# A change to a kernel

A Trainium2 kernel in Tile. Each change is traced through the code before it is run; then its result is given, and at the end why.

## The kernel

This version passes the check below. Parts that the changes do not touch are left out, as marked.

~~~python
import math
from collections import deque
from contextlib import ExitStack
import concourse.bass as bass
import concourse.tile as tile
from concourse import mybir
from concourse.bass import ds
from concourse.masks import make_identity
from concourse._compat import with_exitstack
F32 = mybir.dt.float32
BF16 = mybir.dt.bfloat16
F32R = mybir.dt.float32r
I32 = mybir.dt.int32
I16 = mybir.dt.int16
AF = mybir.ActivationFunctionType
OP = mybir.AluOpType
AX = mybir.AxisListType
SP = mybir.EngineType.SP
PSUM = bass.MemoryType.PSUM
DRAM = bass.MemoryType.DRAM
P = 128
SB = 8
GROUPS = ((0, 8), (8, 8), (16, 6), (22, 6), (28, 6))
K = 34
CAP = P * K
W, T = 8, 3
WCAP = P * T
WSEG = 160
WSTEP = 32
# ... lines 30 to 35 stand in the diff
STEEP = 2.0 ** 60
SPREAD = 60.0
SLOPE = 0.2
EPS = 1e-5
@with_exitstack
def gnn_kernel(ctx: ExitStack, tc: tile.TileContext, x, src, dst, attr4, attr8,
# ... lines 42 to 44 left out
    N, D = x.shape
    E = src.shape[0]
    NB = -(-N // P)
    FULL = N // P
    REST = N - FULL * P
    HD = W1.shape[1]
    H1, DH = al1.shape
    HID, MUL = Wtp.shape[1], Wtp.shape[2]
    NRAD = attr8.shape[1]
    NCHUNK = E // (GP * GK)
    assert NCHUNK * GP * GK == E and E >= CAP and E % (GP * SEG) == 0
    assert D == P and D == 4 * MUL and 2 * HID == P
    ROWT = E // GP
    NPR = (SB + 1) // 2
    WB = P // W
    NSW = NB * WB
    NC = -(-NSW // P)
    NKEY = NB * W
    NQ = 4
    QN = P // NQ
    assert WB % (2 * NQ) == 0
    NROW = (E - WCAP) // WSTEP + 1
    assert NB % HS == 0 and ROWT % WSEG == 0 and REST and HD == P // 2 and (E - WCAP) % WSTEP == 0
# ... lines 68 to 80 stand in the diff
    make_identity(nc, ident)
    slot = const.tile([P, P], F32, name="slot")
    nc.gpsimd.iota(slot, pattern=[[1, P]], base=0, channel_multiplier=0,
                   allow_small_or_imprecise_dtypes=True)
    starts = const.tile([P, NB + 1], F32, name="starts")
# ... lines 86 to 93 left out
    own_w = const.tile([P, NC], F32, name="own_w")
    nc.gpsimd.iota(own_w, pattern=[[W * P, NC]], base=0, channel_multiplier=W,
                   allow_small_or_imprecise_dtypes=True)
    slot_b = const.tile([P, P], BF16, name="slot_b")
    nc.vector.tensor_copy(slot_b, slot)
    ones = const.tile([P, 1], F32, name="ones")
# ... lines 100 to 121 stand in the diff
    both = []
    for name, v in (("di", dst), ("si", src)):
        t = find.tile([GP, ROWT + WCAP], I32, name=name)
        nc.vector.memset(t[:, ROWT:], NB * P)
        rows = v.rearrange("(p t) -> p t", p=GP)
# ... lines 127 to 144 left out
    over = const.tile([1, NB], F32, name="over")
    falls_at_all = const.tile([1, NB], F32, name="falls_at_all")
    n_edges = const.tile([1, NB], F32, name="n_edges")
    wfirst = const.tile([P, NC], I32, name="wfirst")
    runs = dram.tile([NROW, 2, WCAP], I16, name="runs")
    di = both[1]
    nc.vector.tensor_copy(df, di[:, :ROWT + 1])
    falls = find.tile([GP, ROWT], F32, tag="row", name="falls")
    nc.vector.tensor_tensor(falls, df[:, :ROWT], df[:, 1:], op=OP.is_gt)
    fall = find.tile([GP, 1], F32, name="fall")
    nc.vector.tensor_reduce(fall, falls, axis=AX.X, op=OP.max)
# ... lines 156 to 160 left out
    nc.vector.tensor_reduce(nbelow, below, axis=AX.X, op=OP.add)
    ps = small()
# ... lines 163 to 171 left out
        in_offset=bass.IndirectOffsetOnAxis(ap=seg_i[:, 0:1], axis=0))
# ... lines 173 to 188 left out
    nc.vector.tensor_sub(over, ends[:, 0, 1:], first)
    nc.vector.tensor_scalar(over, over, float(CAP), None, op0=OP.is_gt)
    nc.vector.tensor_scalar(falls_at_all, ends[:, 1, :NB], 0.5, None, op0=OP.is_gt)
    nc.vector.tensor_tensor(over, over, falls_at_all, op=OP.max)
# ... lines 193 to 200 stand in the diff
    low = find.tile([GP, ROWT], BF16, name="low")
    nc.vector.tensor_copy(low, low_i)
# ... lines 203 to 209 stand in the diff
        ends = [(GP - 1) * i // n, (GP - 1) * (i + 1) // n]
        for p0, p1, m in [(*ends, per)] + [(GP - 1, GP, NROW - (GP - 1) * per)] * (i == n - 1):
            a = raws[j][p0:p1, :]
            nc.scalar.dma_start(
                runs[p0 * per:p0 * per + (p1 - p0) * m, j, :].rearrange("(p r) t -> p r t", r=m),
# ... lines 215 to 222 left out
    def load_window(b):
        r = window_start(b)
        nc.sync.dma_start(srcw[:, b, :], src[ds(r, CAP)].rearrange("(p k) -> p k", p=P))
        raw_dst[b] = work.tile([P, K], I32, name="dsti", bufs=AHEAD)
        nc.sync.dma_start(raw_dst[b], dst[ds(r, CAP)].rearrange("(p k) -> p k", p=P))
    def shift_window(b):
        nc.vector.tensor_scalar(dstw[:, b, :], raw_dst.pop(b), -float(b * P), None, op0=OP.add)
    def norm_coefs(pool, b0=0, n=NB):
        mv = pool.tile([P, n, 2], F32, name=f"mv{n}")
        for j in range(n):
            st = work.tile([P, 6], F32, name="bnst")
            nc.vector.bn_stats(st, xt[:, b0 + j, :])
            nc.vector.bn_aggr(mv[:, j, :], st)
        sd = pool.tile([P, n], F32, name=f"sd{n}")
        nc.scalar.activation(sd, mv[:, :, 1], AF.Sqrt, bias=eps)
        scale = pool.tile([P, n], F32, name=f"scale{n}")
        nc.vector.reciprocal(scale, sd)
        bias = pool.tile([P, n], F32, name=f"bias{n}")
        nc.vector.scalar_tensor_tensor(bias, mv[:, :, 0], -1.0, scale, op0=OP.mult, op1=OP.mult)
        return scale, bias
    def transposed(srcs, rows, evict):
        ps = bank().rearrange("p (j c) -> p j c", j=4)
        for j, s in enumerate(srcs):
            nc.tensor.transpose(ps[:rows, j, :], s, ident)
        t = work.tile([P, 4, P], F32, name="transp")
        evict(t[:rows, :len(srcs), :], ps[:rows, :len(srcs), :])
        return t
    def gather(G, table, idx, n):
        for c in range(n):
            nc.gpsimd.indirect_dma_start(
                out=G[:, c, :], out_offset=None, in_=table,
                in_offset=bass.IndirectOffsetOnAxis(ap=idx[:, c:c + 1], axis=0))
    def one_hot(dl, n, exact=True):
# ... lines 256 to 265 left out
    def split3(pool, out, x, shape):
        r = pool.tile(shape, F32, name="rest")
        nc.vector.tensor_copy(out[..., 0], x)
        nc.vector.tensor_tensor(r, x, out[..., 0], op=OP.subtract)
        nc.vector.tensor_copy(out[..., 1], r)
        nc.vector.tensor_tensor(out[..., 2], r, out[..., 1], op=OP.subtract)
    def node_hot(b):
        t = aw.tile([P, CAP], BF16, name="oht")
        nc.sync.dma_start(t, dlow[ds(window_start(b), CAP)].partition_broadcast(P))
        nc.vector.tensor_scalar(t, t, own, None, op0=OP.is_equal)
# ... lines 276 to 282 stand in the diff
        nc.vector.tensor_reduce(w[:, :n, :], pe[:, :n * 6 * H].rearrange("p (c j s) -> p c j s", c=n, s=3),
                                axis=AX.X, op=OP.add)
        nc.vector.tensor_tensor(w[:, :n, :], w[:, :n, :], G[:, :n, HD + H:], op=OP.mult)
        m = aw.tile([P, SB, HD + H], F32, name=f"msg{H}")
        nc.vector.tensor_tensor(m[:, :n, HD:], w[:, :n, :H], w[:, :n, H:], op=OP.max)
        nc.vector.tensor_tensor(
            m[:, :n, :HD].rearrange("p c (h d) -> p c h d", h=H),
            G[:, :n, :HD].rearrange("p c (h d) -> p c h d", h=H),
            m[:, :n, HD:][:, :, :, None].to_broadcast([P, n, H, HD // H]), op=OP.mult)
        ms = aw.tile([P, SB, 2, HD + H], F32R, name="halves")
        halve([ms[:, :n, j, :] for j in range(2)], m[:, :n, :])
        for c in range(n):
            nc.tensor.matmul(acc, oh[:, c, :], ms[:, c].rearrange("e s f -> e (s f)"),
# ... lines 296 to 302 stand in the diff
        nc.scalar.copy(oht[:, :n, :], pt[:, :n, :])
        pe = small()
        for c in range(n):
            nc.tensor.matmul(pe[:, c * 2 * H:(c + 1) * 2 * H], oht[:, c, :], erc, start=True, stop=True)
# ... lines 307 to 318 left out
        for c in range(n):
            nc.tensor.matmul(acc, oh[:, c, :], m[:, c, :], start=start and c == 0, stop=stop and c == n - 1)
    def node_max(G, dl, n, H, most):
        oh = one_hot(dl, n, False)
        for c in range(n):
            v = gen.tile([P, H, P], F32, name=f"v{H}")
# ... lines 325 to 331 stand in the diff
            nc.vector.tensor_reduce(mx, pv[:, :H, :], axis=AX.X, op=OP.max)
            nc.vector.tensor_tensor(most, most, mx, op=OP.max)
    def load_chunk(i):
        si = work.tile([P, GK], I32, name="si")
        di = work.tile([P, GK], I32, name="dgi")
        nc.vector.memset(si, 0)
        nc.vector.memset(di, NB * P)
        nc.sync.dma_start(si[:GP, :], src[ds(i * (GP * GK), GP * GK)].rearrange("(p k) -> p k", p=GP))
        nc.sync.dma_start(di[:GP, :], dst[ds(i * (GP * GK), GP * GK)].rearrange("(p k) -> p k", p=GP))
        return si, di
    def flag_of(ap):
        return nc.values_load(ap, min_val=0, max_val=1,
                              skip_runtime_bounds_check_because="flags are 0 or 1")
    def widely(pool, el):
        ext = pool.tile([P, 2], F32, name="ext")
        nc.vector.tensor_reduce(ext[:, 0:1], el, axis=AX.XY, op=OP.max)
        nc.vector.tensor_reduce(ext[:, 1:2], el, axis=AX.XY, op=OP.min)
        nc.vector.tensor_scalar(ext[:, 1:2], ext[:, 1:2], -1.0, None, op0=OP.mult)
        ps = small()
        nc.tensor.transpose(ps[:2, :P], ext, ident)
        far = pool.tile([2, 1], F32, name="far")
        nc.vector.tensor_reduce(far, ps[:2, :P], axis=AX.X, op=OP.max)
        pb = small()
        nc.tensor.matmul(pb[:1, :2], far, ident[:2, :2], start=True, stop=True)
        wide = pool.tile([1, 1], F32, name="wide")
        nc.vector.tensor_reduce(wide, pb[:1, :2], axis=AX.X, op=OP.max)
        nc.vector.tensor_scalar(wide, wide, SPREAD, None, op0=OP.is_gt)
        return wide
    def node_factors(out, er, H):
        nc.vector.tensor_scalar(out[..., :H], er, 0.0, 1.0 - SLOPE, op0=OP.min, op1=OP.mult)
        nc.vector.tensor_scalar(out[..., H:], er, 0.0, SLOPE - 1.0, op0=OP.max, op1=OP.mult)
        nc.scalar.activation(out, out, AF.Exp)
# ... lines 364 to 367 left out
        base = pool.tile([P, 1], F32, name="base")
        def chunk(i, s0, si, di):
            dl = work.tile([P, GK], F32, name="dl")
            nc.vector.tensor_scalar(dl, di, base, None, op0=OP.subtract)
            for s in range(0, GK, GSB):
                G = gath.tile([P, GSB, R], F32, tag="Gg", name="Gg", bufs=2)
# ... lines 374 to 390 left out
                        acc = ps_acc.tile([P, HD + H], F32, tag="acc", name="accg")
# ... lines 392 to 396 left out
    def flags(pool, *why):
        flag = pool.tile([1, NB + 1], F32, name="flag")
        nc.vector.tensor_copy(flag[:, :NB], why[0])
        for w in why[1:]:
            nc.vector.tensor_tensor(flag[:, :NB], flag[:, :NB], w, op=OP.max)
        nc.vector.tensor_reduce(flag[:, NB:], flag[:, :NB], axis=AX.X, op=OP.max)
        flag_i = pool.tile([1, NB + 1], I32, name="flag_i")
        nc.vector.tensor_copy(flag_i, flag)
        return flag_i[:, :NB], flag_i[:, NB:]
# ... lines 406 to 413 left out
    def rows_of(table, b0, n):
        return table[b0 * P:(b0 + n) * P, :].rearrange("(b p) f -> p b f", p=P)
    ext1 = const.tile([D, HD + 2 * H1], F32, name="ext1")
    w1t = transposed([w1_sb], HD, nc.vector.tensor_copy)
    ps = small()
# ... lines 419 to 425 left out
    ps = small()
# ... lines 427 to 429 left out
    R1, R2 = HD + 3 * H1, HD + 1
    C2 = 3 * R2 + 1
    table1 = dram.tile([NB * P, R1], F32, name="table1")
    table2 = dram.tile([NB * P, R2], F32, name="table2")
    table3 = dram.tile([NB * P, D], F32, name="table3")
    counts = [dram.tile([NQ, P, NB * QN], BF16, name=f"counts{b}") for b in range(NB)]
    rhs2d = dram.tile([P, NB, 2, C2], BF16, name="rhs2d")
    er2 = mid.tile([P, NB, 1], F32, name="er2")
    el2 = mid.tile([P, NB, 1], F32, name="el2")
    sel2 = mid.tile([P, NB, 1], F32, name="sel2")
    pq2 = mid.tile([P, NB, 2], F32, name="pq2")
    slot_k = pool.tile([P, NKEY], BF16, name="slot_k")
    nc.gpsimd.iota(slot_k, pattern=[[1, NKEY]], base=-(NKEY // 2), channel_multiplier=0,
# ... lines 443 to 475 stand in the diff
                   allow_small_or_imprecise_dtypes=True)
    NS = ROWT // WSEG
    wbelow = find.tile([GP, NC * P], F32, name="wbelow")
    ps = small()
    for c in range(NC):
        cs = slice(c * P, (c + 1) * P)
# ... lines 482 to 499 left out
    nc.vector.tensor_reduce(wfound, wpart, axis=AX.X, op=OP.add)
    nc.vector.scalar_tensor_tensor(wfound, wseg, float(WSEG), wfound, op0=OP.mult, op1=OP.add)
# ... lines 502 to 506 left out
    nc.scalar.dma_start(b1_sb, bass.AP(tensor=b1.tensor, offset=b1.offset, ap=[[0, P], [1, HD]]))
    b2_sb = const.tile([P, D], F32, name="b2_sb")
    nc.scalar.dma_start(b2_sb, bass.AP(tensor=b2.tensor, offset=b2.offset, ap=[[0, P], [1, D]]))
# ... lines 510 to 527 left out
    nc.vector.tensor_scalar(wtp_sb[:, :, 0:3, :], wtp_sb[:, :, 0:3, :], 1.0 / math.sqrt(HID), None, op0=OP.mult)
    nc.vector.tensor_scalar(wtp_sb[:, :, 3, :], wtp_sb[:, :, 3, :], 1.0 / math.sqrt(3.0 * HID), None, op0=OP.mult)
    wf_sb = const.tile([4 * MUL, 2, 4 * MUL], F32, name="wf_sb")
    nc.vector.memset(wf_sb, 0.0)
    for h in range(2):
# ... lines 533 to 583 stand in the diff
        nc.vector.tensor_tensor(g[:, :n], g[:, :n], b1_sb[:, None, :].to_broadcast([P, n, HD]), op=OP.add)
        e = fin.tile([P, 4, HD], F32, name="e1")
        nc.vector.tensor_scalar(e[:, :n], g[:, :n], 0.0, None, op0=OP.min)
        nc.scalar.activation(e[:, :n], e[:, :n], AF.Exp)
# ... lines 588 to 591 left out
        ps = small()
        for j in range(n):
            nc.tensor.matmul(ps[:, 2 * j:2 * j + 2], gt[:HD, j, :], ext2, start=True, stop=True)
        ps = ps[:, :2 * n].rearrange("p (b j) -> p b j", j=2)
        bs = ds(b0, n)
# ... lines 597 to 603 left out
        el = fin.tile([P, 4, 1], F32, name="elc")
# ... lines 605 to 611 left out
        r = rr[:, :n]
        nc.scalar.copy(r[:, :, :, :R2], x[:, :n])
        nc.vector.tensor_tensor(x[:, :n], x[:, :n], r[:, :, :, :R2], op=OP.subtract)
# ... lines 615 to 635 stand in the diff
            G = gath.tile([P, SB, R1], F32, tag="G", name="G")
            gather(G, table1, srcw[:, b, s:s + n], n)
            attend(G, dstw[:, b, s:s + n], n, oht[:, s:s + n, :], pq3[:, b].rearrange("p j s -> p (j s)"), H1,
# ... lines 639 to 664 stand in the diff
            bs = slice(b0, b0 + n)
            g = fin.tile([P, 4, HD], F32, name="g2")
            shares(fin, g[:, :n], acc2[:, bs, :], n, 1)
            gt = transposed([g[:, j, :] for j in range(n)], HD, nc.scalar.copy)
# ... lines 669 to 674 left out
            scale, bias = norm_coefs(fin, b0, n)
            t3 = fin.tile([P, 4, D], F32, name="t3")
            for j0 in range(0, n, 2):
                js = range(j0, min(j0 + 2, n))
                m = len(js)
                hs = []
# ... lines 681 to 707 left out
        behind = iter(())
        for b0 in range(0, NB, 2):
            n = min(2, NB - b0)
            ct = dense.tile([P, 2, NQ, NB, QN], BF16, name="ct")
# ... lines 712 to 719 left out
                ramp = dense.tile([P, HS, 2 * P], BF16, name="ramp")
                up = dense.tile([P, HS, 2 * P], BF16, name="up")
# ... lines 722 to 737 left out
            acc = acc[:, :n, :2 * C2].rearrange("p k (j c) -> p k j c", j=2)
            for k in range(n):
                b = b0 + k
                nc.vector.tensor_reduce(parts[:, k], acc[:, k, :, :3 * R2].rearrange("p j (s f) -> p j f s", s=3),
                                        axis=AX.X, op=OP.add)
                nc.vector.tensor_reduce(deg[:, b:b + 1], acc[:, k, :, C2 - 1], axis=AX.X, op=OP.add)
                nc.vector.tensor_scalar(parts[:, k, 1, :], parts[:, k, 1, :], pq2[:, b, 1:2], None, op0=OP.mult)
                nc.vector.scalar_tensor_tensor(acc2[:, b, :], parts[:, k, 0, :], pq2[:, b, 0:1], parts[:, k, 1, :],
                                               op0=OP.mult, op1=OP.add)
            if b0 % 4 == 2 or b0 + n == NB:
# ... lines 748 to 773 stand in the diff
        pa = small()
        nc.tensor.transpose(pa[:n * NRAD, :P], a8.rearrange("p c r -> p (c r)"), ident)
        a8t = cw.tile([SB * NRAD, P], F32, name="a8t")
        nc.scalar.copy(a8t[:n * NRAD, :], pa[:n * NRAD, :P])
# ... lines 778 to 794 left out
        m = cw.tile([P, SB, 2, 4, MUL], F32, name="mid", bufs=1)
# ... lines 796 to 812 left out
        nc.vector.tensor_tensor(m[:, :n, 1, 0, :], w[:, :, 3, :], dot[:, :n, 0, :], op=OP.mult)
        nc.vector.tensor_tensor(m[:, :n, 1, 1:, :], w02[:, :n, 1, :][:, :, None, :].to_broadcast(s4), e1, op=OP.mult)
        for h in range(2):
            halve([ms[:, :n, j, h] for j in range(2)], m[:, :n, h])
# ... lines 817 to 825 stand in the diff
            nc.sync.dma_start(a4, attr4[ds(r, CAP), :].rearrange("(p k) f -> p k f", p=P))
# ... lines 827 to 881 stand in the diff
          'L1_gnn_W_mlp1', 'L1_gnn_W_mlp2', 'L1_gnn_W_tp', 'L1_gnn_Wf0', 'L1_gnn_Wf1']
def kernel(**inputs):
    import numpy as np
# ... lines 885 to 888 left out
    for name in _NAMES:
        a = np.ascontiguousarray(inputs[name])
        arrays[f"in_{name}"] = a
        args.append(nc.dram_tensor(f"in_{name}", a.shape, mybir.dt.from_np(a.dtype), kind="ExternalInput").ap())
    shape = tuple(np.asarray(inputs['x']).shape)
    args.append(nc.dram_tensor("out_x", shape, F32, kind="ExternalOutput").ap())
# ... lines 895 to 898 left out
~~~

## The check

Each version is built for the chip and then run in the instruction-level simulator with its race detector on. The run must end, and the outputs must be finite and agree with the reference within bounds. A version can fail by a data race, a semaphore race, a deadlock, NaN or inf, wrong values, a read of memory that it has not written, or a refusal by the build. The simulator fills memory that was never written with NaN and refuses most reads of bytes that still belong to an earlier tile. Tile gives a tile its slot at its first write; tiles of one tag take their slots in the order in which the code first writes them, while other ready work may be reordered; a deadlock over slots is found when the kernel is built.

## Change 1, to the kernel above

~~~diff
--- before.py
+++ after.py
@@ -30,6 +30,7 @@
 HS = 7
 LAG = 5
 AHEAD = 4
+DENSE1, LAG_D = 12, 10
 GP, GK, GSB = 125, 16, 4
 SEG = 40
 FAR = 1.0e30
@@ -68,13 +69,17 @@
     const = ctx.enter_context(tc.tile_pool(name="const", bufs=1))
     dram = ctx.enter_context(tc.tile_pool(name="dram", bufs=1, space=DRAM))
     work = ctx.enter_context(tc.tile_pool(name="work", bufs=2))
-    ps_big = ctx.enter_context(tc.tile_pool(name="ps_big", bufs=2, space=PSUM))
-    ps_sm = ctx.enter_context(tc.tile_pool(name="ps_sm", bufs=2, space=PSUM))
     ps_acc = ctx.enter_context(tc.tile_pool(name="ps_acc", bufs=2, space=PSUM))
+    ps_one = ExitStack()
+    ps_sm = ps_one.enter_context(tc.tile_pool(name="ps_sm", bufs=2, space=PSUM))
+    ps_pe = ps_one.enter_context(tc.tile_pool(name="ps_pe", bufs=1, space=PSUM))
+    ps_dn = ps_one.enter_context(tc.tile_pool(name="ps_dn", bufs=1, space=PSUM))
     def big():
         return ps_big.tile([P, 8, P], F32, tag="big", name="big")
     def small():
         return ps_sm.tile([P, 512], F32, tag="small", name="small")
+    def quad():
+        return small().rearrange("p (j c) -> p j c", j=4)
     def bank():
         return ps_acc.tile([P, 512], F32, tag="acc", name="bank")
     ident = const.tile([P, P], F32, name="ident")
@@ -100,22 +105,22 @@
     nc.vector.memset(ones, 1.0)
     eps = const.tile([P, 1], F32, name="eps")
     nc.vector.memset(eps, EPS)
-    xt = const.tile([P, NB, D], F32, name="xt")
-    nc.vector.memset(xt[:, FULL, :], 0.0)
     def load_x():
+        nc.vector.memset(xt[:, FULL, :], 0.0)
         for b in range(0, FULL, 8):
             n = min(8, FULL - b)
             (nc.scalar, nc.sync)[b // 8 % 2].dma_start(
                 xt[:, b:b + n, :], x[b * P:(b + n) * P, :].rearrange("(b p) f -> p b f", p=P))
         nc.scalar.dma_start(xt[:REST, FULL, :], x[FULL * P:, :])
-    att = ExitStack()
-    mid = att.enter_context(tc.tile_pool(name="mid", bufs=1))
-    gen = att.enter_context(tc.tile_pool(name="gen", bufs=1))
+    mid = ctx.enter_context(tc.tile_pool(name="mid", bufs=1))
+    gen = ctx.enter_context(tc.tile_pool(name="gen", bufs=1))
     one = ExitStack()
     pool = one.enter_context(tc.tile_pool(name="att1", bufs=1))
     fin = one.enter_context(tc.tile_pool(name="fin1", bufs=1))
     aw = one.enter_context(tc.tile_pool(name="aw", bufs=2))
     seek = ExitStack()
+    pre = seek.enter_context(tc.tile_pool(name="pre1", bufs=1))
+    xt = pre.tile([P, NB, D], F32, name="xt0")
     df = seek.enter_context(tc.tile_pool(name="df", bufs=1)).tile([GP, ROWT + 1], F32, name="df")
     listed = ExitStack()
     find = listed.enter_context(tc.tile_pool(name="find", bufs=1))
@@ -193,8 +198,8 @@
     nc.vector.tensor_sub(n_edges, ends[:, 0, 1:], ends[:, 0, :NB])
     raws = []
     for t in both:
-        raw = pool.tile([P, T * NSW * 2], I16, name="raw", bufs=2)
-        nc.scalar.copy(raw[:GP, :ROWT + WCAP], t)
+        raw = pool.tile([P, ROWT + WCAP], BF16, tag="row", name="raw", bufs=2)[:GP].bitcast(I16)
+        nc.scalar.copy(raw, t)
         raws.append(raw)
     low_i = find.tile([GP, ROWT], I32, tag="row", name="low_i")
     nc.vector.tensor_scalar(low_i, di[:, :ROWT], P - 1, None, op0=OP.bitwise_and)
@@ -203,7 +208,6 @@
     dlow = dram.tile([E], BF16, name="dlow")
     nc.sync.dma_start(dlow.rearrange("(p t) -> p t", p=GP), low)
     listed.close()
-    lot, keyt = (raw.bitcast(F32).rearrange("p (t w) -> p t w", t=T) for raw in raws)
     def write_runs(i, n):
         per = ROWT // WSTEP
         j, i, n = i * 2 // n, i % (n // 2), n // 2
@@ -276,7 +280,7 @@
         return t.rearrange("n (p k) -> n k p", k=K)
     def attend(G, dl, n, oht, pq, H, acc, start, stop):
         oh = one_hot(dl, n)
-        pe = small()
+        pe = ps_pe.tile([P, 512], F32, tag="pe", name="pe")
         for c in range(n):
             nc.tensor.matmul(pe[:, c * 6 * H:(c + 1) * 6 * H], oht[:, c, :], pq, start=True, stop=True)
         w = aw.tile([P, SB, 2 * H], F32, name=f"w{H}")
@@ -296,7 +300,7 @@
                              start=start and c == 0, stop=stop and c == n - 1)
     def attend_general(G, dl, n, erc, H, acc, start, stop):
         oh = one_hot(dl, n, False)
-        pt = big()
+        pt = quad()
         for c in range(n):
             nc.tensor.transpose(pt[:, c, :], oh[:, c, :], ident)
         oht = gen.tile([P, GSB, P], F32, name="ohtg")
@@ -325,7 +329,7 @@
             nc.vector.tensor_scalar(oh[:, c, :], oh[:, c, :], -1.0, FAR, op0=OP.add, op1=OP.mult)
             nc.vector.tensor_tensor(v, oh[:, c, :][:, None, :].to_broadcast([P, H, P]),
                                     G[:, c, HD:HD + H][:, :, None].to_broadcast([P, H, P]), op=OP.add)
-            pv = big()
+            pv = quad()
             for h in range(H):
                 nc.tensor.transpose(pv[:, h, :], v[:, h, :], ident)
             mx = gen.tile([P, H], F32, name=f"mx{H}")
@@ -443,33 +447,34 @@
                    allow_small_or_imprecise_dtypes=True)
     pq3 = pool.tile([P, NB, 2 * H1, 3], BF16, name="pq3")
     er1 = pool.tile([P, NB, H1], F32, name="er1")
-    with tc.tile_pool(name="pre1", bufs=1) as pre:
-        t1 = pre.tile([P, NB, R1], F32, name="t1")
-        scale, bias = norm_coefs(pre)
-        for b0 in range(0, NB, 4):
-            bs = range(b0, min(b0 + 4, NB))
-            hs = []
-            for b in bs:
-                h = work.tile([P, D], F32, name="h", bufs=4)
-                nc.scalar.activation(h, xt[:, b, :], AF.Relu, bias=bias[:, b:b + 1], scale=scale[:, b:b + 1])
-                hs.append(h)
-            ht = transposed(hs, D, nc.vector.tensor_copy)
-            ps = small()
-            w = HD + 2 * H1
-            for j in range(len(bs)):
-                nc.tensor.matmul(ps[:, j * w:(j + 1) * w], ht[:, j, :], ext1, start=True, stop=True)
-            ps = ps[:, :len(bs) * w].rearrange("p (b f) -> p b f", f=w)
-            nc.scalar.copy(t1[:, b0:b0 + len(bs), :HD + H1], ps[:, :, :HD + H1])
-            nc.vector.tensor_copy(er1[:, b0:b0 + len(bs), :], ps[:, :, HD + H1:])
-        el = pre.tile([P, NB, H1], F32, name="el")
-        nc.vector.tensor_scalar(el, t1[:, :, HD:HD + H1], SPREAD, -SPREAD, op0=OP.min, op1=OP.max)
-        nc.scalar.activation(t1[:, :, HD + H1:HD + 2 * H1], el, AF.Exp)
-        nc.scalar.activation(t1[:, :, HD + 2 * H1:], el, AF.Exp, scale=SLOPE)
-        nc.sync.dma_start(rows_of(table1, 0, NB), t1)
-        pq = pre.tile([P, NB, 2 * H1], F32, name="pq")
-        node_factors(pq, er1, H1)
-        split3(pre, pq3, pq, [P, NB, 2 * H1])
-        wide1 = widely(pool, t1[:, :, HD:HD + H1])
+    t1 = pre.tile([P, NB, R1], F32, name="t1")
+    scale, bias = norm_coefs(pre)
+    for b0 in range(0, NB, 4):
+        bs = range(b0, min(b0 + 4, NB))
+        hs = []
+        for b in bs:
+            h = work.tile([P, D], F32, name="h", bufs=4)
+            nc.scalar.activation(h, xt[:, b, :], AF.Relu, bias=bias[:, b:b + 1], scale=scale[:, b:b + 1])
+            hs.append(h)
+        ht = transposed(hs, D, nc.vector.tensor_copy)
+        ps = small()
+        w = HD + 2 * H1
+        for j in range(len(bs)):
+            nc.tensor.matmul(ps[:, j * w:(j + 1) * w], ht[:, j, :], ext1, start=True, stop=True)
+        ps = ps[:, :len(bs) * w].rearrange("p (b f) -> p b f", f=w)
+        nc.scalar.copy(t1[:, b0:b0 + len(bs), :HD + H1], ps[:, :, :HD + H1])
+        nc.vector.tensor_copy(er1[:, b0:b0 + len(bs), :], ps[:, :, HD + H1:])
+    el = pre.tile([P, NB, H1], F32, name="el")
+    nc.vector.tensor_scalar(el, t1[:, :, HD:HD + H1], SPREAD, -SPREAD, op0=OP.min, op1=OP.max)
+    nc.scalar.activation(t1[:, :, HD + H1:HD + 2 * H1], el, AF.Exp)
+    nc.scalar.activation(t1[:, :, HD + 2 * H1:], el, AF.Exp, scale=SLOPE)
+    nc.sync.dma_start(rows_of(table1, 0, NB), t1)
+    pq = pool.tile([P, NB, 2 * H1], F32, name="pq")
+    node_factors(pq, er1, H1)
+    split3(pre, pq3, pq, [P, NB, 2 * H1])
+    sel1 = pool.tile([P, NB, H1], F32, name="sel1")
+    nc.vector.tensor_scalar(sel1, t1[:, :, HD:HD + H1], STEEP, None, op0=OP.mult)
+    wide1 = widely(pool, t1[:, :, HD:HD + H1])
     find = seek.enter_context(tc.tile_pool(name="wfind", bufs=1))
     wstarts = find.tile([GP, NC * P], F32, name="wstarts")
     nc.gpsimd.iota(wstarts, pattern=[[W, NC * P]], base=0, channel_multiplier=0,
@@ -533,51 +538,76 @@
         for i in range(4):
             nc.scalar.dma_start(wf_sb[i * MUL:(i + 1) * MUL, h, i * MUL:(i + 1) * MUL],
                                 (Wf1 if i else Wf0)[h * MUL:(h + 1) * MUL, :])
-    nc.vector.tensor_tensor(xt, xt, b2_sb[:, None, :].to_broadcast([P, NB, D]), op=OP.add)
+    NG = NB - DENSE1
+    dn = one.enter_context(tc.tile_pool(name="dn", bufs=2))
+    C1 = 3 * (DH + 1)
+    W1R = 2 * H1 * C1 + 2
+    rhs1 = dram.tile([P, NB, W1R], BF16, name="rhs1")
+    deg1 = pool.tile([P, DENSE1], F32, name="deg1")
+    def fill_rhs1(b0, n):
+        t = dn.tile([P, HS, R1], F32, name="t1c", bufs=1)
+        nc.sync.dma_start(t[:, :n], rows_of(table1, b0, n))
+        x = dn.tile([P, HS, 2, H1, DH + 1], F32, name="x1", bufs=1)
+        for j in range(2):
+            ex = t[:, :n, HD + (1 + j) * H1:HD + (2 + j) * H1]
+            nc.vector.tensor_tensor(x[:, :n, j, :, :DH], t[:, :n, :HD].rearrange("p b (h d) -> p b h d", h=H1),
+                                    ex[:, :, :, None].to_broadcast([P, n, H1, DH]), op=OP.mult)
+            nc.vector.tensor_copy(x[:, :n, j, :, DH:], ex[:, :, :, None])
+        r = dn.tile([P, HS, W1R], BF16, name="rc")
+        nc.vector.memset(r[:, :, 2 * H1 * C1:], 1.0)
+        for j in range(2):
+            rj = r[:, :, j * H1 * C1:(j + 1) * H1 * C1].rearrange("p b (f s) -> p b f s", s=3)
+            xj = x[:, :n, j].rearrange("p b h d -> p b (h d)")
+            nc.scalar.copy(rj[..., 0], xj)
+            nc.vector.tensor_tensor(xj, xj, rj[..., 0], op=OP.subtract)
+            nc.scalar.copy(rj[..., 1], xj)
+            nc.vector.tensor_tensor(rj[..., 2], xj, rj[..., 1], op=OP.subtract)
+        nc.sync.dma_start(rhs1[:, b0:b0 + n], r)
     cut = one.enter_context(tc.tile_pool(name="cut", bufs=1))
-    def cut_windows():
-        for c in range(NC):
-            run = cut.tile([P, 2, WCAP], I16, name="run")
-            nc.gpsimd.indirect_dma_start(
-                out=run.rearrange("p j t -> p (j t)"), out_offset=None, in_=runs.rearrange("n j t -> n (j t)"),
-                in_offset=bass.IndirectOffsetOnAxis(ap=wfirst[:, c:c + 1], axis=0))
-            si, di = run[:, 0, :], run[:, 1, :]
-            hi = cut.tile([P, WCAP], I16, name="hi")
-            nc.vector.tensor_scalar(hi, si, 7, None, op0=OP.logical_shift_right)
-            key = cut.tile([P, WCAP], F32, name="key")
-            far = cut.tile([P, WCAP], F32, name="far")
-            nc.vector.tensor_scalar(key, di, own_w[:, c:c + 1], -float(NKEY // 2), op0=OP.subtract, op1=OP.add)
-            nc.vector.tensor_scalar(far, key, NKEY // 2 - (W - 1) / 2, None, op0=OP.add)
-            nc.vector.tensor_tensor(far, far, far, op=OP.mult)
-            nc.vector.tensor_scalar(far, far, -W * W / 4, 0.0, op0=OP.add, op1=OP.max)
-            nc.vector.scalar_tensor_tensor(key, hi, float(W), key, op0=OP.mult, op1=OP.add)
-            nc.vector.scalar_tensor_tensor(key, far, 1e4, key, op0=OP.mult, op1=OP.add)
-            nc.vector.tensor_scalar(hi, si, P - 1, None, op0=OP.bitwise_and)
-            lo = far
-            nc.vector.tensor_copy(lo, hi)
-            m = min(P, NSW - c * P)
-            ps = big()
+    def cut_windows(c):
+        run = cut.tile([P, 2, WCAP], I16, name="run")
+        nc.gpsimd.indirect_dma_start(
+            out=run.rearrange("p j t -> p (j t)"), out_offset=None, in_=runs.rearrange("n j t -> n (j t)"),
+            in_offset=bass.IndirectOffsetOnAxis(ap=wfirst[:, c:c + 1], axis=0))
+        si, di = run[:, 0, :], run[:, 1, :]
+        hi = cut.tile([P, WCAP], I16, name="hi")
+        nc.vector.tensor_scalar(hi, si, 7, None, op0=OP.logical_shift_right)
+        key = cut.tile([P, WCAP], F32, name="key")
+        far = cut.tile([P, WCAP], F32, name="far")
+        nc.vector.tensor_scalar(key, di, own_w[:, c:c + 1], -float(NKEY // 2), op0=OP.subtract, op1=OP.add)
+        nc.vector.tensor_scalar(far, key, NKEY // 2 - (W - 1) / 2, None, op0=OP.add)
+        nc.vector.tensor_tensor(far, far, far, op=OP.mult)
+        nc.vector.tensor_scalar(far, far, -W * W / 4, 0.0, op0=OP.add, op1=OP.max)
+        nc.vector.scalar_tensor_tensor(key, hi, float(W), key, op0=OP.mult, op1=OP.add)
+        nc.vector.scalar_tensor_tensor(key, far, 1e4, key, op0=OP.mult, op1=OP.add)
+        nc.vector.tensor_scalar(hi, si, P - 1, None, op0=OP.bitwise_and)
+        lo = far
+        nc.vector.tensor_copy(lo, hi)
+        m = min(P, NSW - c * P)
+        turned = []
+        for name, v, copy in (("lot", lo, nc.vector.tensor_copy), ("keyt", key, nc.scalar.copy)):
+            ps = quad()
             for j in range(T):
-                nc.tensor.transpose(ps[:, j, :m], lo[:m, j * P:(j + 1) * P], ident[:m, :m])
-                nc.tensor.transpose(ps[:, 4 + j, :m], key[:m, j * P:(j + 1) * P], ident[:m, :m])
-            nc.vector.tensor_copy(lot[:, :, c * P:c * P + m], ps[:, :T, :m])
-            nc.scalar.copy(keyt[:, :, c * P:c * P + m], ps[:, 4:4 + T, :m])
+                nc.tensor.transpose(ps[:, j, :m], v[:m, j * P:(j + 1) * P], ident[:m, :m])
+            t = cut.tile([P, T, P], F32, name=name, bufs=2)
+            copy(t[:, :, :m], ps[:, :T, :m])
+            turned.append(t)
+        return turned
     gath = one.enter_context(tc.tile_pool(name="gath", bufs=6))
     build = one.enter_context(tc.tile_pool(name="build", bufs=2))
     def count(b, quarter, ca, i):
-        ps = big().rearrange("p a b -> p (a b)")
+        lot, keyt = tables[b * WB // P]
         for k in range(2):
-            sw = b * WB + quarter * (WB // NQ) + i + k
+            ps = small()
+            sw = (b * WB + quarter * (WB // NQ) + i + k) % P
             lo = build.tile([P, T, P], BF16, name="lo1", bufs=3)
             ky = build.tile([P, T, NKEY], BF16, name="key1", bufs=3)
             for j in range(T):
                 nc.vector.tensor_scalar(lo[:, j, :], slot_b, lot[:, j, sw:sw + 1], None, op0=OP.is_equal)
                 nc.vector.tensor_scalar(ky[:, j, :], slot_k, keyt[:, j, sw:sw + 1], None, op0=OP.is_equal)
             for j in range(T):
-                nc.tensor.matmul(ps[:, k * 512:k * 512 + NKEY], lo[:, j, :], ky[:, j, :],
-                                 start=j == 0, stop=j == T - 1)
-        nc.scalar.copy(ca[:, :, i * W:(i + 2) * W].rearrange("p h (k d) -> p k h d", k=2),
-                       ps.rearrange("p (k x) -> p k x", k=2)[:, :, :NKEY].rearrange("p k (h d) -> p k h d", d=W))
+                nc.tensor.matmul(ps[:, :NKEY], lo[:, j, :], ky[:, j, :], start=j == 0, stop=j == T - 1)
+            nc.scalar.copy(ca[:, :, (i + k) * W:(i + k + 1) * W], ps[:, :NKEY].rearrange("p (h d) -> p h d", d=W))
     def finish1(b0, n, acc):
         g = fin.tile([P, 4, HD], F32, name="g1")
         shares(fin, g[:, :n], acc, n, H1)
@@ -615,21 +645,122 @@
         nc.scalar.copy(r[:, :, :, R2:2 * R2], x[:, :n])
         nc.vector.tensor_tensor(r[:, :, :, 2 * R2:3 * R2], x[:, :n], r[:, :, :, R2:2 * R2], op=OP.subtract)
         nc.sync.dma_start(rhs2d[:, bs], r)
-    steps = [(b, quarter, i) for b in range(NB) for quarter in range(NQ) for i in range(0, WB // NQ, 2)]
-    done = 0
+    over1 = pool.tile([1, NB], F32, name="over1")
+    nc.vector.tensor_copy(over1, over)
+    def miscounted(pool, deg, edges, n):
+        many = pool.tile([P, n], F32, name=f"many{n}")
+        nc.vector.tensor_scalar(many, deg, 256.0, None, op0=OP.is_gt)
+        ps = small()
+        nc.tensor.matmul(ps[:1, :n], ones, deg, start=True, stop=True)
+        nc.tensor.matmul(ps[:1, P:P + n], ones, many, start=True, stop=True)
+        miss = pool.tile([1, n], F32, name=f"miss{n}")
+        nc.vector.tensor_tensor(miss, ps[:1, :n], edges, op=OP.subtract)
+        nc.vector.tensor_tensor(miss, miss, ps[:1, P:P + n], op=OP.subtract)
+        nc.vector.tensor_scalar(miss, miss, -0.5, None, op0=OP.is_lt)
+        return miss
+    HH = H1 // 2 * C1
+    def dense1():
+        def load(b0, n, h0):
+            ct = dn.tile([P, 2, NQ, HS, QN], BF16, name="ctc")
+            for k in range(n):
+                for quarter in range(NQ):
+                    nc.sync.dma_start(ct[:, k, quarter].rearrange("p h d -> p (h d)"),
+                                      counts[b0 + k][quarter, :, h0 * QN:(h0 + HS) * QN])
+            r = dn.tile([P, HS, W1R], BF16, name="rc")
+            nc.sync.dma_start(r, rhs1[:, h0:h0 + HS])
+            return ct, r
+        for b0 in range(NG, NB, 2):
+            n = min(2, NB - b0)
+            ahead = load(b0, n, 0)
+            erb = dn.tile([P, H1, 2 * P], F32, name="erb", bufs=1)
+            for h in range(0, H1, 2):
+                pe = bank()
+                for j in range(2):
+                    for k in range(n):
+                        c = j * 2 * P + k * P
+                        nc.tensor.matmul(pe[:, c:c + P], er1[:, b0 + k, h + j:h + j + 1].to_broadcast([P, P]), ident,
+                                         start=True, stop=True)
+                nc.scalar.copy(erb[:, h:h + 2, :n * P], pe.rearrange("p (j c) -> p j c", j=2)[:, :, :n * P])
+            ups = [ps_dn.tile([P, 512], F32, tag=f"up{k}", name=f"up{k}")[:, :2 * H1 * C1].rearrange(
+                "p (h j f) -> p h j f", h=H1, j=2) for k in range(n)]
+            every = ps_dn.tile([P, 2, 2 * P], F32, tag="every", name="every")
+            yield
+            for h0 in range(0, NB, HS):
+                ct, r = ahead
+                if h0 + HS < NB:
+                    ahead = load(b0, n, h0 + HS)
+                by_head = r[:, :, :2 * H1 * C1].rearrange("p b (j h f) -> p b j h f", j=2, h=H1)
+                for h in range(H1):
+                    ramp = dn.tile([P, HS, 2 * P], BF16, name="ramp1")
+                    up = pool.tile([P, ROWT + WCAP], BF16, tag="row", name="up1", bufs=2)[:, :HS * 2 * P].rearrange(
+                        "p (h a) -> p h a", h=HS)
+                    for i in range(HS):
+                        nc.scalar.activation(ramp[:, i, :n * P], erb[:, h, :n * P], AF.Relu,
+                                             bias=sel1[:, h0 + i, h:h + 1], scale=STEEP)
+                    nc.vector.tensor_tensor(up[:, :, :n * P].rearrange("p h (a d) -> p h a d", d=QN),
+                                            ramp[:, :, :n * P].rearrange("p h (a d) -> p h a d", d=QN),
+                                            ct[:, :n].rearrange("p k a h d -> p h (k a) d"), op=OP.min)
+                    if h == 0:
+                        for i in range(HS):
+                            for j in range(2):
+                                nc.tensor.matmul(every[:HH + 1, j, :n * P].rearrange("p (k d) -> p k d", d=QN),
+                                                 r[:, i, (2 + j) * HH:(3 + j) * HH + 1],
+                                                 ct[:, :n, :, i, :].rearrange("p k a d -> p (k a) d"),
+                                                 start=h0 + i + j == 0, stop=h0 + i + j == NB)
+                    for i in range(HS):
+                        for k in range(n):
+                            nc.tensor.matmul(ups[k][:, h], up[:, i, k * P:(k + 1) * P], by_head[:, i, :, h, :],
+                                             start=h0 + i + h == 0, stop=h0 + i + h == NB + H1 - 2)
+                    yield
+            whole = dn.tile([HH + 1, 2, 2 * P], F32, name="whole", bufs=1)
+            nc.scalar.copy(whole[:, :, :n * P], every[:HH + 1, :, :n * P])
+            turned = bank().rearrange("p (k j c) -> p k j c", k=2, j=2)
+            for k in range(n):
+                for j in range(2):
+                    nc.tensor.transpose(turned[:, k, j, :HH + 1], whole[:, j, k * P:(k + 1) * P],
+                                        ident[:HH + 1, :HH + 1])
+            s2 = dn.tile([P, 2, H1, DH + 1], F32, name="s2", bufs=1)
+            v = dn.tile([P, 2, 2, H1, DH + 1], F32, name="v1", bufs=1)
+            for k in range(n):
+                nc.vector.tensor_reduce(s2[:, k].rearrange("p (j h) d -> p j (h d)", j=2),
+                                        turned[:, k, :, :HH].rearrange("p j (f s) -> p j f s", s=3),
+                                        axis=AX.X, op=OP.add)
+                for j in range(2):
+                    nc.vector.tensor_reduce(v[:, k, j], ups[k][:, :, j].rearrange("p h (d s) -> p h d s", s=3),
+                                            axis=AX.X, op=OP.add)
+            nc.vector.tensor_copy(deg1[:, b0 - NG:b0 - NG + n, None], turned[:, :n, 1, HH:HH + 1])
+            nc.vector.tensor_tensor(v[:, :n, 1], s2[:, :n], v[:, :n, 1], op=OP.subtract)
+            for j in range(2):
+                nc.vector.tensor_tensor(v[:, :n, j], v[:, :n, j],
+                                        pq[:, b0:b0 + n, j * H1:(j + 1) * H1, None].to_broadcast([P, n, H1, DH + 1]),
+                                        op=OP.mult)
+            sums = fin.tile([P, 2, HD + H1], F32, name="sumsd")
+            nc.vector.tensor_add(sums[:, :n, :HD].rearrange("p k (h d) -> p k h d", h=H1), v[:, :n, 0, :, :DH],
+                                 v[:, :n, 1, :, :DH])
+            nc.vector.tensor_add(sums[:, :n, HD:, None], v[:, :n, 0, :, DH:], v[:, :n, 1, :, DH:])
+            finish1(b0, n, sums[:, :n, :])
+            yield
+    split = NG // (P // WB) * (P // WB)
+    order = [*range(split, NB), *range(split)]
+    steps = [(b, quarter, i) for b in order for quarter in range(NQ) for i in range(0, WB // NQ, 2)]
+    chunks = list(dict.fromkeys(b * WB // P for b in order))
+    tables = {}
+    behind = dense1()
+    n_dense = -(-DENSE1 // 2) * (2 + H1 * (NB // HS))
+    done = taken = 0
     for b in range(AHEAD):
         load_window(b)
     for b in range(AHEAD):
         shift_window(b)
-    for b in range(NB):
+    for b in range(NG):
         acc = ps_acc.tile([P, 2 * (HD + H1)], F32, tag="acc", name="acc")
         if b % 4 == 0:
             sums = fin.tile([P, 4, HD + H1], F32, name="sums1", bufs=2)
         if b == LAG:
-            cut_windows()
+            tables[chunks[0]] = cut_windows(chunks[0])
         if b + AHEAD < NB:
             load_window(b + AHEAD)
-        if 0 < b + AHEAD - 1 < NB and b:
+        if b:
             shift_window(b + AHEAD - 1)
         oht = node_hot(b)
         for q, (s, n) in enumerate(GROUPS):
@@ -639,26 +770,49 @@
                    acc, s == 0, s + n == K)
             if b + 1 < LAG:
                 write_runs(b * len(GROUPS) + q, (LAG - 1) * len(GROUPS))
-            due = len(steps) * ((b - LAG) * K + s + n) // ((NB - LAG) * K)
+            if b == 1 or b == 2 and q < NB // HS - len(GROUPS):
+                fill_rhs1(((b - 1) * len(GROUPS) + q) * HS, HS)
+            due = len(steps) * ((b - LAG) * K + s + n) // ((NG - LAG) * K)
             for cb, quarter, i in steps[done:max(done, due)]:
                 if i == 0:
                     ca = build.tile([P, NB, QN], BF16, name="ca")
+                    c = chunks.index(cb * WB // P) + 1
+                    if quarter == 0 and c < NC and chunks[c] not in tables:
+                        tables[chunks[c]] = cut_windows(chunks[c])
                 count(cb, quarter, ca, i)
                 if i + 2 == WB // NQ:
                     nc.scalar.dma_start(counts[cb][quarter], ca.rearrange("p h d -> p (h d)"))
             done = max(done, due)
+            due = n_dense * ((b - LAG_D) * K + s + n) // ((NG - LAG_D) * K)
+            for _ in range(max(0, due - taken)):
+                next(behind, None)
+            taken = max(taken, due)
         nc.scalar.copy(sums[:, b % 4, :], acc[:, :HD + H1])
         nc.vector.tensor_add(sums[:, b % 4, :], sums[:, b % 4, :], acc[:, HD + H1:])
-        if b % 4 == 3 or b == NB - 1:
+        if b % 4 == 3 or b == NG - 1:
             finish1(b // 4 * 4, b % 4 + 1, sums[:, :b % 4 + 1, :])
-    again, some = flags(pool, over, wide1.to_broadcast([1, NB]))
+    deque(behind, 0)
+    for b in range(NG + AHEAD - 1, NB):
+        if b >= NG + AHEAD:
+            load_window(b)
+        shift_window(b)
+    nc.vector.tensor_tensor(over1[:, NG:], over[:, NG:], miscounted(pool, deg1, n_edges[:, NG:], DENSE1), op=OP.max)
+    again, some = flags(pool, over1, wide1.to_broadcast([1, NB]))
     once_more(pool, gath, table1, R1, er1, H1, again, some, lambda b, tot: finish1(b, 1, tot), None)
     one.close()
+    ps_one.close()
+    ps_big = ctx.enter_context(tc.tile_pool(name="ps_big", bufs=2, space=PSUM))
+    ps_sm = ctx.enter_context(tc.tile_pool(name="ps_sm2", bufs=2, space=PSUM))
+    xt = ctx.enter_context(tc.tile_pool(name="xt", bufs=1)).tile([P, NB, D], F32, name="xt")
+    def load_inputs():
+        load_x()
+        nc.gpsimd.tensor_tensor(xt, xt, b2_sb[:, None, :].to_broadcast([P, NB, D]), op=OP.add)
     with tc.tile_pool(name="att2", bufs=1) as pool, tc.tile_pool(name="dense", bufs=2) as dense, \
             tc.tile_pool(name="fin2", bufs=1) as fin:
         rhs2 = pool.tile([P, NB, 2, C2], BF16, name="rhs2")
         for h0 in range(0, NB, HS):
             nc.sync.dma_start(rhs2[:, h0:h0 + HS], rhs2d[:, h0:h0 + HS])
+        load_inputs()
         acc2 = pool.tile([P, NB, R2], F32, name="acc2")
         deg = pool.tile([P, NB], F32, name="deg")
         def finish2(b0, n):
@@ -748,26 +902,16 @@
                 deque(behind, 0)
                 behind = finish2(b0 // 4 * 4, b0 + n - b0 // 4 * 4)
         deque(behind, 0)
-        many = pool.tile([P, NB], F32, name="many")
-        nc.vector.tensor_scalar(many, deg, 256.0, None, op0=OP.is_gt)
-        ps = small()
-        nc.tensor.matmul(ps[:1, :NB], ones, deg, start=True, stop=True)
-        nc.tensor.matmul(ps[:1, P:P + NB], ones, many, start=True, stop=True)
-        miss = pool.tile([1, NB], F32, name="miss")
-        nc.vector.tensor_tensor(miss, ps[:1, :NB], n_edges, op=OP.subtract)
-        nc.vector.tensor_tensor(miss, miss, ps[:1, P:P + NB], op=OP.subtract)
-        nc.vector.tensor_scalar(miss, miss, -0.5, None, op0=OP.is_lt)
+        miss = miscounted(pool, deg, n_edges, NB)
         wide2 = widely(pool, el2)
         again, some = flags(pool, miss, falls_at_all, wide2.to_broadcast([1, NB]))
         def all2():
-            load_x()
-            nc.vector.tensor_tensor(xt, xt, b2_sb[:, None, :].to_broadcast([P, NB, D]), op=OP.add)
+            load_inputs()
             for b0 in range(0, NB, 4):
                 deque(finish2(b0, min(4, NB - b0)), 0)
         def keep2(b, tot):
             nc.vector.tensor_copy(acc2[:, ds(b, 1), :], tot)
         once_more(pool, dense, table2, R2, er2, 1, again, some, keep2, all2)
-    att.close()
     cw = ctx.enter_context(tc.tile_pool(name="cw", bufs=2))
     def convolve(G, dl, n, a4, a8, acc, start, stop):
         oh = one_hot(dl, n)
@@ -817,9 +961,31 @@
         for c in range(n):
             nc.tensor.matmul(acc, oh[:, c, :], ms[:, c].rearrange("e s h i u -> e (s h i u)"),
                              start=start and c == 0, stop=stop and c == n - 1)
+    sin = math.sin(math.pi / 8.0) / math.sqrt(2.0 * MUL) / math.sqrt(20.0)
+    def finish3(a, b, n):
+        pt = small()
+        for j in range(2):
+            nc.tensor.transpose(pt[:, j * D:(j + 1) * D], a[:, j * D:(j + 1) * D], ident)
+        at = cw.tile([P, 2, D], F32, name="at")
+        nc.scalar.copy(at, pt[:, :2 * D].rearrange("p (j f) -> p j f", j=2))
+        ps = small()
+        for j in range(2):
+            nc.tensor.matmul(ps[:, :D], at[:, j, :], wf_sb[:, j, :], start=j == 0, stop=j == 1)
+        o = cw.tile([P, D], F32, name="o")
+        xb = xt[:, ds(b, 1), :].rearrange("p o f -> p (o f)")
+        nc.vector.scalar_tensor_tensor(o[:, :MUL], ps[:, :MUL], sin, xb[:, :MUL], op0=OP.mult, op1=OP.add)
+        nc.vector.scalar_tensor_tensor(
+            o[:, MUL:].rearrange("p (u i) -> p i u", i=3),
+            ps[:, MUL:D].rearrange("p (i u) -> p i u", i=3), sin,
+            xb[:, MUL:].rearrange("p (u i) -> p i u", i=3), op0=OP.mult, op1=OP.add)
+        nc.sync.dma_start(out[ds(b * P, n), :], o[:n, :])
     with tc.tile_pool(name="conv", bufs=1) as pool, tc.tile_pool(name="gath3", bufs=6) as gath:
-        acc3 = pool.tile([P, NB, 2 * D], F32, name="acc3")
         again, some = flags(pool, over)
+        def sums3(acc):
+            a = cw.tile([P, 2 * D], F32, name="acc3")
+            nc.scalar.copy(a, acc[:, :2 * D])
+            nc.vector.tensor_add(a, a, acc[:, 2 * D:])
+            return a
         for b in range(NB):
             r = window_start(b)
             a4 = cw.tile([P, K, 4], F32, name="a4", bufs=3)
@@ -827,55 +993,45 @@
             a8 = cw.tile([P, K, NRAD], F32, name="a8", bufs=3)
             nc.sync.dma_start(a8, attr8[ds(r, CAP), :].rearrange("(p k) f -> p k f", p=P))
             acc = bank()
-            for s, n in GROUPS:
+            for q, (s, n) in enumerate(GROUPS):
                 cs = slice(s, s + n)
                 G = gath.tile([P, SB, D], F32, tag="G", name="G")
                 gather(G, table3, srcw[:, b, cs], n)
                 convolve(G, dstw[:, b, cs], n, a4[:, cs, :], a8[:, cs, :], acc, s == 0, s + n == K)
-            nc.scalar.copy(acc3[:, b, :], acc[:, :2 * D])
-            nc.vector.tensor_add(acc3[:, b, :], acc3[:, b, :], acc[:, 2 * D:])
+                if b and q == 0:
+                    finish3(done, b - 1, P)
+            done = sums3(acc)
+        finish3(done, FULL, REST)
         tot3 = pool.tile([P, 2 * D], F32, name="tot3")
         base = pool.tile([P, 1], F32, name="base")
+        def general3(b, n):
+            with tc.If(flag_of(again[0:1, ds(b, 1)]) > 0):
+                nc.vector.tensor_copy(base, starts[:, ds(b, 1)])
+                nc.vector.memset(tot3, 0.0)
+                with tc.For_i(0, NCHUNK, 1) as i:
+                    si, di = load_chunk(i)
+                    dl = work.tile([P, GK], F32, name="dl")
+                    nc.vector.tensor_scalar(dl, di, base, None, op0=OP.subtract)
+                    at = []
+                    for f, attr in ((4, attr4), (NRAD, attr8)):
+                        t = cw.tile([P, GK, f], F32, name=f"a{f}g")
+                        nc.vector.memset(t, 0.0)
+                        nc.sync.dma_start(t[:GP], attr[ds(i * (GP * GK), GP * GK), :].rearrange(
+                            "(p k) f -> p k f", p=GP))
+                        at.append(t)
+                    acc = bank()
+                    for s in range(0, GK, GSB):
+                        cs = slice(s, s + GSB)
+                        G = gath.tile([P, SB, D], F32, tag="G", name="Gg")
+                        gather(G, table3, si[:, cs], GSB)
+                        convolve(G, dl[:, cs], GSB, at[0][:, cs, :], at[1][:, cs, :], acc, s == 0, s + GSB == GK)
+                    for j in range(2):
+                        nc.vector.tensor_add(tot3, tot3, acc[:, j * 2 * D:(j + 1) * 2 * D])
+                finish3(tot3, b, n)
         with tc.If(flag_of(some[0:1, 0:1]) > 0):
-            with tc.For_i(0, NB, 1) as b:
-                with tc.If(flag_of(again[0:1, ds(b, 1)]) > 0):
-                    nc.vector.tensor_copy(base, starts[:, ds(b, 1)])
-                    nc.vector.memset(tot3, 0.0)
-                    with tc.For_i(0, NCHUNK, 1) as i:
-                        si, di = load_chunk(i)
-                        dl = work.tile([P, GK], F32, name="dl")
-                        nc.vector.tensor_scalar(dl, di, base, None, op0=OP.subtract)
-                        at = []
-                        for f, attr in ((4, attr4), (NRAD, attr8)):
-                            t = cw.tile([P, GK, f], F32, name=f"a{f}g")
-                            nc.vector.memset(t, 0.0)
-                            nc.sync.dma_start(t[:GP], attr[ds(i * (GP * GK), GP * GK), :].rearrange(
-                                "(p k) f -> p k f", p=GP))
-                            at.append(t)
-                        acc = bank()
-                        for s in range(0, GK, GSB):
-                            cs = slice(s, s + GSB)
-                            G = gath.tile([P, SB, D], F32, tag="G", name="Gg")
-                            gather(G, table3, si[:, cs], GSB)
-                            convolve(G, dl[:, cs], GSB, at[0][:, cs, :], at[1][:, cs, :], acc, s == 0, s + GSB == GK)
-                        for j in range(2):
-                            nc.vector.tensor_add(tot3, tot3, acc[:, j * 2 * D:(j + 1) * 2 * D])
-                    nc.vector.tensor_copy(acc3[:, ds(b, 1), :].rearrange("p o f -> p (o f)"), tot3)
-        sin = math.sin(math.pi / 8.0) / math.sqrt(2.0 * MUL) / math.sqrt(20.0)
-        for b in range(NB):
-            at = transposed([acc3[:, b, j * D:(j + 1) * D] for j in range(2)], D, nc.scalar.copy)
-            ps = small()
-            for j in range(2):
-                nc.tensor.matmul(ps[:, :D], at[:, j, :], wf_sb[:, j, :], start=j == 0, stop=j == 1)
-            o = work.tile([P, D], F32, name="o", bufs=4)
-            nc.vector.scalar_tensor_tensor(o[:, :MUL], ps[:, :MUL], sin, xt[:, b, :MUL],
-                                           op0=OP.mult, op1=OP.add)
-            nc.vector.scalar_tensor_tensor(
-                o[:, MUL:].rearrange("p (u i) -> p i u", i=3),
-                ps[:, MUL:D].rearrange("p (i u) -> p i u", i=3), sin,
-                xt[:, b, MUL:].rearrange("p (u i) -> p i u", i=3), op0=OP.mult, op1=OP.add)
-            n = P if b < FULL else REST
-            nc.sync.dma_start(out[b * P:b * P + n, :], o[:n, :])
+            with tc.For_i(0, FULL, 1) as b:
+                general3(b, P)
+            general3(FULL, REST)
 _NAMES = ['x', 'src', 'dst', 'edge_attr_4', 'edge_attr_8',
           'L0_gnn_W1', 'L0_gnn_al1', 'L0_gnn_ar1', 'L0_gnn_b1', 'L0_gnn_W2', 'L0_gnn_al2', 'L0_gnn_ar2', 'L0_gnn_b2',
           'L1_gnn_W_lin0_feat', 'L1_gnn_W_lin1_feat', 'L1_gnn_W_lin0_self', 'L1_gnn_W_lin1_self',
~~~

### Trace

**1. Hunks, in order.**
- Constants: `DENSE1, LAG_D = 12, 10`.
- PSUM: `ps_big` leaves the first phase. `ps_sm`, `ps_pe` and `ps_dn` go in stack `ps_one`; `quad()` is new.
- `xt` moves from `const` to `pre`; `mid` and `gen` go on `ctx`.
- `raw` becomes a BF16 tile, tag `row`, bitcast to I16. The shared `lot, keyt` view goes.
- `attend` takes `ps_pe`; the general paths take `quad()`.
- The table1 block is dedented; `pq` and `sel1` go in `pool`.
- New: `fill_rhs1`, per-chunk `cut_windows(c)`, one bank per `count` window, `miscounted`, `dense1`.
- Main loop: `NG` blocks, reordered counts, dense steps. Then the late window loads, `over1`, and a new `xt` with `load_inputs`.
- Convolution: `finish3` per block replaces `acc3`; `general3` is new.

**2. Sizes.** `NB % HS == 0`, `ROWT % WSEG == 0` and the two fills left at `q < NB // HS - len(GROUPS)` fit NB=49, FULL=48, ROWT=1600 and E=200000. This is an inference. Then NG=37, NSW=784, NC=7, NKEY=392. `quad()` in `node_max` suits H1=4, DH=16, giving C1=51, W1R=410, HH=102. The input shapes are not printed.

**3. PSUM banks.** Phase one holds acc 2, small 2, pe 1, and up0, up1, every 1 each: 8. After `ps_one.close()` it is acc 2, big 2×2, small 2: 8 again. `small()` reads the rebound `ps_sm`. No printed first-phase line calls `big()` before `ps_big` is bound.

**4. Can slots deadlock?** In block b, `acc` holds one `acc` slot. The dense step takes `bank()` twice for `erb`, each freed by its `nc.scalar.copy(erb...`, and later `turned`, whose last reader is the `deg1` copy before `finish1` calls `transposed`. No yield lies between `turned` and that copy, so one free slot suffices. `attend_general` needs `pt` and `pe`: two small slots, two exist.

**5. Do `raw` and `up1` collide?** Both use tag `row`, two slots. `write_runs` reads raws while `b + 1 < LAG`, up to b=3. The first dense step is at b=10, q=0: due = 180·8//918 = 1. `up1` needs 7·256 = 1792 of 1984 elements. All readers of the raws are traced earlier, so the release closes it. The body after `a = raws[j][p0:p1, :]` is left out, so how it rebuilds the bitcast view cannot be checked.

**6. Counting order.** split = 37//8·8 = 32; order is 32..48 then 0..31, chunks 4,5,6,0,1,2,3. `tables[chunks[0]]` is set at b=5, before the first steps (392·8//1088 = 2). Entering chunk 4 cuts chunk 5 into the second slot. Entering chunk 5 cuts chunk 6 over chunk 4's slot, after all its reads. For chunk 6, m=16 columns are written; block 48 reads `sw` = 768%128 up to 15. At b=36 due is 392, so every count is emitted.

**7. Does dense read counts before they are written?** The first `load` needs blocks 37 and 38, at positions 5 and 6: 56 steps. At b=10, q=0 the counting line runs first and reaches 392·178//1088 = 64. Pair p starts near x=153p+5, with about 55p+63 steps done against 56+16p needed. The margin grows. `rhs1` is filled at b=1 (five) and b=2 (two): offsets 0..42, all 49 blocks.

**8. Accumulation flags.** `every` is one bank, [P,2,256]. Start fires only at h0+i+j=0, stop at 42+6+1=49. Does j=1 lack a start? Its columns' bits were cleared by the j=0 start, which clears the whole 2 KiB bank over the quadrants written (the Trainium skill, PSUM), so it overwrites first. 103 output partitions touch all four quadrants in both cases. `ups[k]`: start only at h0=i=h=0, stop at 42+6+3 = 51 = NB+H1-2. Heads 1..3 find clear bits. The four `erb` matmuls each start in one bank, but none accumulates later.

**9. Layouts.** `r` columns are (j,h,d,s), then two ones. `every` slices are 204:307 and 306:409; the second ends on column 408, a one, which becomes `turned[..., 1, HH]`, the degree. `s2` reduces (j h) halves of 34×3, matching. `up` pairs (k a) with d=32, the order of `ct`. Three free dimensions throughout. `erb[m,n]` = er[n] through the identity, and the bias is `sel1`, per source: right orientation. Inactive sum = total − active; since active edges have el > −er, the cancellation error stays small against the active term.

**10. `rc`, `ctc` rotation.** Two slots: the current one and `ahead`. A third load comes after the last traced reader of the oldest. In `fill_rhs1`, `r` is wholly written: 408 columns by three splits per j, two by the memset.

**11. Windows.** b=36 loads 40 and shifts 39. The tail shifts 40 without loading, then loads and shifts 41..48. All of `srcw` and `dstw` exist before the convolution.

**12. `xt` twice.** Phase one reads `xt0` only in `norm_coefs` and the Relu. The first `load_x()` call is left out; it cannot stand before `xt = pre.tile`, as those lines are printed. Phase two zeroes block FULL, loads, then adds b2 on GpSimd: SBUF only, legal, once per load. `all2` reloads and adds again, as its result needs.

**13. Phase three.** `finish3(done, b - 1, P)` reads the tile of the previous trip; tag `acc3` has two slots, so block b's `sums3` takes the other. `finish3(done, FULL, REST)` writes the last rows. `general3` rewrites `out` only under a flag, from the same sync queue. Queue order alone would not order these two writes of `out`; on unflagged data the second never issues.

**14. Space.** `dn` adds about 39 KiB and `cut` 6; `xt` (24.5) and the smaller raws (about 11) return most. The total cannot be formed. Later `acc3` of 49 KiB goes while `mid` and `gen` stay.

**15. Weighing.** No fault was found. The riskiest access is dense `load` of `counts[37..38]`; the counting loop placed before `next(behind, None)`, with 64 steps against 56, closes it. What remains is the hidden rebuild of the bitcast `raw` view, SBUF space and the inferred H1. The forecast is a pass.

Verdict before the run: it passes the check (chance of passing: 82 in 100).

### Result

The version passed the check. It also gave the right result on a Trainium2 chip.

## Why change 1 passed

A near version produced NaN or inf:

~~~text
NonfiniteError: counts38_272 has 28672 nan elements, 100%
~~~

From that version to this one:

~~~diff
--- before.py
+++ after.py
@@ -31,5 +31,5 @@
 LAG = 5
 AHEAD = 4
-DENSE1, LAG_D = 12, 9
+DENSE1, LAG_D = 12, 10
 GP, GK, GSB = 125, 16, 4
 SEG = 40
@@ -704,13 +704,12 @@
                         for i in range(HS):
                             for j in range(2):
-                                w = HH + j
-                                nc.tensor.matmul(every[:w, j, :n * P].rearrange("p (k d) -> p k d", d=QN),
-                                                 r[:, i, (2 + j) * HH:(2 + j) * HH + w],
+                                nc.tensor.matmul(every[:HH + 1, j, :n * P].rearrange("p (k d) -> p k d", d=QN),
+                                                 r[:, i, (2 + j) * HH:(3 + j) * HH + 1],
                                                  ct[:, :n, :, i, :].rearrange("p k a d -> p (k a) d"),
-                                                 start=h0 + i + j == 0, stop=h0 + i == NB - 1)
+                                                 start=h0 + i + j == 0, stop=h0 + i + j == NB)
                     for i in range(HS):
                         for k in range(n):
                             nc.tensor.matmul(ups[k][:, h], up[:, i, k * P:(k + 1) * P], by_head[:, i, :, h, :],
-                                             start=h0 + i + h == 0, stop=h0 + i == NB - 1)
+                                             start=h0 + i + h == 0, stop=h0 + i + h == NB + H1 - 2)
                     yield
             whole = dn.tile([HH + 1, 2, 2 * P], F32, name="whole", bufs=1)
~~~

The place closest to breaking is the first dense `load`, which reads all four quarters of `counts[37]` and `counts[38]` from DRAM. These blocks stand at positions 5 and 6 of `order`, at 8 counting steps each, so 56 steps must be written first.

With `LAG_D = 10`, dense work starts at b=10, q=0. The counting loop, printed before `next(behind, None)`, has then reached 392·178//1088 = 64 steps.

With `LAG_D = 9` it starts at b=9, q=0, with 180·8//952 = 1 step due, while counting has reached only 392·144//1088 = 51. Steps 48 and 49 complete quarter 0 of block 38; quarter 1 still lacks step 51, so quarters 1 to 3 are unwritten. The read is traced before the write, so no dependency makes it wait.

The message fits: it names `counts38`, and one quarter slice is 128 partitions × `HS * QN` = 224, or 28672 elements, all NaN. Which quarter is likely quarter 1; the message does not name it.

The rule comes from the code and the simulator's NaN fill: the counting of a pair must be written, in code order, ahead of its `load`. NB = 49 is inferred, and the message's block number agrees with it; the size does not depend on NB.

The trace in hindsight. The forecast was right. Step 7 decided it: 64 steps done against 56 needed, and "about 55p+63 steps done against 56+16p needed" recounts correctly for later pairs. Step 15 named this same access as the riskiest.



Steps 2 and 4 to 11 rest on inferred NB or H1. Step 5 leaves the rebuilt `raw` view open, step 12 the first `load_x()` call, and step 14 the SBUF total; all rest on left-out lines. The pass settles that the build found space and that the left-out lines work on this input. The flagged paths, such as `general3` in step 13, the result does not show to have run.

To carry over. When a software pipeline's start lag or processing order changes, compute how many producer steps stand before the consumer's first read in code order, and compare that with the last step which fills everything the read covers, for the first item and for the later ones.
